# A change to a kernel

A Trainium2 kernel in Tile. Each change is traced through the code before it is run; then its result is given, and at the end why.

## The reference

~~~python
import numpy as np
import jax
import jax.numpy as jnp
def _softmax(x, axis=-1):
    return jax.nn.softmax(x, axis=axis)
def _gelu(x):
    return jax.nn.gelu(x, approximate=True)
def _silu(x):
    return jax.nn.silu(x)
def _sigmoid(x):
    return jax.nn.sigmoid(x)
def _layernorm(x, axis=-1, eps=1e-05):
    m = jnp.mean(x, axis=axis, keepdims=True)
    v = jnp.var(x, axis=axis, keepdims=True)
    return (x - m) / jnp.sqrt(v + eps)
def _scatter_add(tgt, idx, src, axis=0):
    return tgt.at[idx].add(src)
def _segment_sum(src, seg, n):
    return jax.ops.segment_sum(src, seg, n)
kernel_name = 'mk_sandwich_d1_jaxref_r4_a9de32'
def setup_inputs(seed: int=0):
    np.random.seed(seed)
    _w = jnp.asarray
    def _L0_attn_setup():
        import jax, jax.numpy as jnp
        import numpy as np
        B, S, D, H = (2, 512, 512, 16)
        HD = D // H
        SCALE = 1.0 / np.sqrt(D).astype(np.float32)
        key = jax.random.key(seed)
        k1, k2, k3 = jax.random.split(key, 3)
        x = jax.random.normal(k1, (B, S, D), dtype=jnp.float32)
        W_qkv = jax.random.normal(k2, (3 * D, D), dtype=jnp.float32) * (1.0 / np.sqrt(D))
        W_proj = jax.random.normal(k3, (D, D), dtype=jnp.float32) * (1.0 / np.sqrt(D))
        return {'x': x, 'W_qkv': W_qkv, 'W_proj': W_proj}
    _L0_attn_in = _L0_attn_setup()
    def _L0_ffn_setup():
        import jax, jax.numpy as jnp
        import numpy as np
        B, S, D = (2, 512, 512)
        MOE_D = 352
        E = 16
        K = 6
        ALPHA = 0.001
        def _moe_forward(x, gate_w, w_gate, w_up, w_down):
            b, s, d = x.shape
            T = b * s
            h = x.reshape(T, d)
            logits = h @ gate_w.T
            scores = jax.nn.softmax(logits.astype(jnp.float32), axis=-1)
            topk_w, topk_idx = jax.lax.top_k(scores, K)
            cw = jnp.zeros((T, E), jnp.float32)
            cw = cw.at[jnp.arange(T)[:, None], topk_idx].add(topk_w)
            y = jnp.zeros((T, d), x.dtype)
            for e in range(E):
                g = h @ w_gate[e].T
                u = h @ w_up[e].T
                out = jax.nn.silu(g) * u @ w_down[e].T
                y = y + cw[:, e:e + 1].astype(x.dtype) * out
            counts = jnp.sum(jax.nn.one_hot(topk_idx.reshape(b, s * K), E, dtype=jnp.float32), axis=1)
            ce = counts * (E / (s * K))
            scores_bse = scores.reshape(b, s, E)
            aux = jnp.mean(jnp.sum(ce * scores_bse.mean(axis=1), axis=1)) * ALPHA
            return (y.reshape(b, s, d), aux)
        key = jax.random.key(seed)
        ks = jax.random.split(key, 5)
        sd = 1.0 / np.sqrt(D)
        sm = 1.0 / np.sqrt(MOE_D)
        return {'x': jax.random.normal(ks[0], (B, S, D), jnp.float32), 'gate_w': jax.random.normal(ks[1], (E, D), jnp.float32) * sd, 'w_gate': jax.random.normal(ks[2], (E, MOE_D, D), jnp.float32) * sd, 'w_up': jax.random.normal(ks[3], (E, MOE_D, D), jnp.float32) * sd, 'w_down': jax.random.normal(ks[4], (E, D, MOE_D), jnp.float32) * sm}
    _L0_ffn_in = _L0_ffn_setup()
    _d = {'L0_attn_x': _L0_attn_in['x'], 'L0_attn_W_qkv': _L0_attn_in['W_qkv'], 'L0_attn_W_proj': _L0_attn_in['W_proj'], 'L0_ffn_gate_w': _L0_ffn_in['gate_w'], 'L0_ffn_w_gate': _L0_ffn_in['w_gate'], 'L0_ffn_w_up': _L0_ffn_in['w_up'], 'L0_ffn_w_down': _L0_ffn_in['w_down']}
    _x0 = _d['L0_attn_x']
    _d['L0_attn_x'] = jax.random.normal(jax.random.fold_in(jax.random.key(seed), 1), (1, 2048, 512), dtype=_x0.dtype)
    del _x0
    return _d
def reference(L0_attn_x, L0_attn_W_qkv, L0_attn_W_proj, L0_ffn_gate_w, L0_ffn_w_gate, L0_ffn_w_up, L0_ffn_w_down):
    def _L0_attn_ref(x, W_qkv, W_proj):
        import jax, jax.numpy as jnp
        import numpy as np
        B, S, D, H = (2, 512, 512, 16)
        HD = D // H
        SCALE = 1.0 / np.sqrt(D).astype(np.float32)
        b, s, d = x.shape
        qkv = x @ W_qkv.T
        q, k, v = jnp.split(qkv, 3, axis=-1)
        q = q.reshape(b, s, H, HD).transpose(0, 2, 1, 3)
        k = k.reshape(b, s, H, HD).transpose(0, 2, 1, 3)
        v = v.reshape(b, s, H, HD).transpose(0, 2, 1, 3)
        attn = jnp.einsum('bhqd,bhkd->bhqk', q, k) * SCALE
        causal = jnp.tril(jnp.ones((s, s), dtype=bool))
        attn = jnp.where(causal[None, None], attn, -jnp.inf)
        probs = jax.nn.softmax(attn, axis=-1)
        out = jnp.einsum('bhqk,bhkd->bhqd', probs, v)
        out = out.transpose(0, 2, 1, 3).reshape(b, s, d)
        return out @ W_proj.T
    def _L0_ffn_ref(x, gate_w, w_gate, w_up, w_down):
        import jax, jax.numpy as jnp
        import numpy as np
        B, S, D = (2, 512, 512)
        MOE_D = 352
        E = 16
        K = 6
        ALPHA = 0.001
        def _moe_forward(x, gate_w, w_gate, w_up, w_down):
            b, s, d = x.shape
            T = b * s
            h = x.reshape(T, d)
            logits = h @ gate_w.T
            scores = jax.nn.softmax(logits.astype(jnp.float32), axis=-1)
            topk_w, topk_idx = jax.lax.top_k(scores, K)
            cw = jnp.zeros((T, E), jnp.float32)
            cw = cw.at[jnp.arange(T)[:, None], topk_idx].add(topk_w)
            y = jnp.zeros((T, d), x.dtype)
            for e in range(E):
                g = h @ w_gate[e].T
                u = h @ w_up[e].T
                out = jax.nn.silu(g) * u @ w_down[e].T
                y = y + cw[:, e:e + 1].astype(x.dtype) * out
            counts = jnp.sum(jax.nn.one_hot(topk_idx.reshape(b, s * K), E, dtype=jnp.float32), axis=1)
            ce = counts * (E / (s * K))
            scores_bse = scores.reshape(b, s, E)
            aux = jnp.mean(jnp.sum(ce * scores_bse.mean(axis=1), axis=1)) * ALPHA
            return (y.reshape(b, s, d), aux)
        y, _aux = _moe_forward(x, gate_w, w_gate, w_up, w_down)
        return y
    x = L0_attn_x
    x = x + _layernorm(_L0_attn_ref(_layernorm(x, axis=-1), L0_attn_W_qkv, L0_attn_W_proj), axis=-1)
    x = x + _layernorm(_L0_ffn_ref(_layernorm(x, axis=-1), L0_ffn_gate_w, L0_ffn_w_gate, L0_ffn_w_up, L0_ffn_w_down), axis=-1)
    return x
_drawn_inputs = setup_inputs
def setup_inputs(seed=0):
    import zlib
    import numpy as np
    out = dict(_drawn_inputs(seed))
    spreads = {}
    factors = {}
    for name, (base, spread) in spreads.items():
        noise = np.random.default_rng([zlib.crc32(name.encode()), seed]).standard_normal(out[name].shape)
        drawn = base * np.exp(spread * noise) if base else spread * noise
        out[name] = jnp.asarray(drawn.astype(out[name].dtype))
    for name, factor in factors.items():
        out[name] = (out[name] * factor).astype(out[name].dtype)
    return out
~~~

## The kernel

This version passes the check below. Parts that the changes do not touch are left out, as marked.

~~~python
from contextlib import ExitStack
import concourse.bass as bass
import concourse.tile as tile
from concourse import mybir
from concourse.bass import ds, ts
from concourse.masks import make_causal_mask, make_identity
from concourse._compat import with_exitstack
F32 = mybir.dt.float32
F32R = mybir.dt.float32r
BF16 = mybir.dt.bfloat16
I32 = mybir.dt.int32
AF = mybir.ActivationFunctionType
ALU = mybir.AluOpType
AX = mybir.AxisListType
ET = mybir.EngineType
PSUM = bass.MemoryType.PSUM
DRAM = bass.MemoryType.DRAM
P = 128
EPS = 1e-5
TOPK = 6
NEG = -1e30
S, D, H, HD = 2048, 512, 16, 32
E, F = 16, 352
NT, NB, KC = S // P, S // 512, D // P
SCALE = float(D) ** -0.5
FCH = (128, 128, 96)
OFF_UP = KC * F
OFF_DN = 2 * KC * F
WCOL = OFF_DN + len(FCH) * D
NU = 111
# ... lines 31 to 36 stand in the diff
    tc: tile.TileContext,
    x: bass.AP,
    w_qkv: bass.AP,
    w_proj: bass.AP,
    gate_w: bass.AP,
    w_exp: bass.AP,
    out: bass.AP,
):
    nc = tc.nc
    V, A, G, T, SP = nc.vector, nc.scalar, nc.gpsimd, nc.tensor, nc.sync
# ... lines 47 to 52 stand in the diff
    G.memset(neg_half, -0.5)
    mask = const.tile([P, 512], F32, name="mask")
    G.memset(mask[:, : 3 * P], 0.0)
    make_causal_mask(nc, mask[:, 3 * P :], mask_val=NEG)
    ones32 = const.tile([P, HD], F32, name="ones32")
    G.memset(ones32, 1.0)
    onesb = const.tile([P, P], BF16, name="onesb")
    G.memset(onesb, 1.0)
    upper = const.tile([P, P], BF16, name="upper")
    G.memset(upper, 1.0)
    G.affine_select(
        out=upper, in_=upper, pattern=[[1, P]], compare_op=ALU.is_gt, fill=0.0, base=0, channel_multiplier=-1
    )
    desc = const.tile([P, E], F32, name="desc")
    G.iota(desc, pattern=[[-1, E]], base=E, channel_multiplier=0, allow_small_or_imprecise_dtypes=True)
    ebase = const.tile([P, E], F32, name="ebase")
    G.iota(ebase, pattern=[[S, E]], base=0, channel_multiplier=0, allow_small_or_imprecise_dtypes=True)
    tokid = const.tile([P, NT], F32, name="tokid")
    G.iota(tokid, pattern=[[P, NT]], base=0, channel_multiplier=1, allow_small_or_imprecise_dtypes=True)
    gw = const.tile([P, KC, E], F32, name="gw")
    sels = const.tile([P, NT + 1, E], BF16, name="sels")
    V.memset(sels[:, 0, :], 0.0)
    q2 = [[dram.tile([2, HD, 4, 512], F32, name=f"q2_{m}_{b}") for b in range(NB)] for m in range(KC)]
    k2 = [[dram.tile([2, HD, 4, 512], F32, name=f"k2_{m}_{b}") for b in range(NB)] for m in range(KC)]
    wsplit = [dram.tile([E * P, WCOL], F32, name=f"wsplit{k}") for k in range(2)]
    hn_d = dram.tile([S + P, D], F32, name="hn_d")
    x1_d = dram.tile([S, D], F32, name="x1_d")
# ... lines 80 to 98 stand in the diff
    def rstd_of(mv, n):
        ve = stat.tile([P, n], F32, tag=f"ve{n}", name="ve")
        V.tensor_scalar(ve, mv, EPS, None, ALU.add)
        rstd = stat.tile([P, n], F32, tag=f"rstd{n}", name="rstd")
        G.tensor_tensor(rstd, ve, neg_half[:, :n], ALU.pow)
        return rstd
    def stats(src, mv):
        st = stat.tile([P, V.BN_STATS_DIM], F32, tag="st", name="st")
        V.bn_stats(out=st, in_=src)
        V.bn_aggr(out=mv, in_=st)
    def mm3(ps, wh, wl, xh, xl, first, last):
# ... lines 110 to 115 stand in the diff
        wph = vpool.tile([P, KC, D], F32R, name="wph")
        wpl = vpool.tile([P, KC, D], F32R, name="wpl")
        spl = actx.enter_context(tc.tile_pool(name="spl", bufs=2))
        NJ = 8
        JW = WCOL // NJ
        jobs = [(e, j) for e in range(E) for j in range(NJ)]
        job_n = [0]
        def split_job():
            if not jobs:
                return
            e, j = jobs.pop(0)
            job_n[0] += 1
            raw = spl.tile([P, JW], F32, tag="raw", name="raw")
            SP.dma_start(out=raw, in_=w_exp[ts(e, P), ts(j, JW)])
            hi = spl.tile([P, JW], F32R, tag="hi", name="whi")
            lo = spl.tile([P, JW], F32R, tag="lo", name="wlo")
# ... lines 132 to 137 stand in the diff
            name="ps_at", bufs=3, space=PSUM
        ) as ps_at:
            wqh = wpool.tile([P, KC, 3 * D], F32R, name="wqh")
            wql = wpool.tile([P, KC, 3 * D], F32R, name="wql")
            for b in range(NB):
                xh = xtp.tile([P, KC, 512], F32R, tag="xh", name="xh")
                xl = xtp.tile([P, KC, 512], F32R, tag="xl", name="xl")
                mv = stat.tile([P, 4, 2], F32, tag="mv4", name="mv")
                xs = []
                for t in range(4):
                    xt = xa.tile([P, D], F32, tag="x", name="xt", bufs=5)
                    SP.dma_start(out=xt, in_=x[ts(4 * b + t, P), :])
                    stats(xt, mv[:, t, :])
                    xs.append(xt)
                rstd = rstd_of(mv[:, :, 1], 4)
                for t in range(4):
                    xn = xa.tile([P, D], F32, tag="xn", name="xn")
                    V.tensor_scalar(xn, xs[t], mv[:, t, 0:1], rstd[:, t : t + 1], ALU.subtract, ALU.mult)
                    tp = ps_at.tile([P, KC, P], F32, tag="t", name="tp")
                    for c in range(KC):
                        T.transpose(tp[:, c, :], xn[:, ts(c, P)], ident)
                    split(xh[:, :, ts(t, P)], xl[:, :, ts(t, P)], tp, V)
                if b == 0:
                    for n in range(3):
                        for c in range(KC):
                            raw = xa.tile([P, D], F32, tag="raw", name="raw", bufs=3)
                            A.dma_start(out=raw, in_=w_qkv[ts(c, P), ts(n, D)])
                            split(wqh[:, c, ts(n, D)], wql[:, c, ts(n, D)], raw, G if c % 2 else V)
                    A.dma_start(out=gw, in_=gate_w.rearrange("(c p) e -> p c e", p=P))
                for m in range(2 * KC):
                    ps = ps_a.tile([P, 512], F32, tag="mm", name="ps")
                    for c in range(KC):
                        mm3(ps, wqh[:, c, ts(m, P)], wql[:, c, ts(m, P)], xh[:, c, :], xl[:, c, :], c == 0, c == KC - 1)
                    hi = xa.tile([P, 512], F32R, tag="qhi", name="qhi")
                    lo = xa.tile([P, 512], F32R, tag="qlo", name="qlo")
                    split(hi, lo, ps, V)
                    dst, r = (q2[m][b], 0) if m < KC else (k2[m - KC][b], 1)
                    SP.dma_start(out=dst[r].rearrange("d h t -> h d t"), in_=hi.bitcast(F32))
                    SP.dma_start(out=dst[1 - r].rearrange("d h t -> h d t"), in_=lo.bitcast(F32))
                    split_job()
                for t in range(4):
                    ps = ps_a.tile([P, 512], F32, tag="mm", name="ps")
                    wv = slice(2 * D, 3 * D)
                    for c in range(KC):
# ... lines 182 to 187 stand in the diff
                        split(wph[:, c, :], wpl[:, c, :], raw, G)
        att = actx.enter_context(tc.tile_pool(name="att", bufs=1))
        fin = actx.enter_context(tc.tile_pool(name="fin", bufs=2))
        ps_s = actx.enter_context(tc.tile_pool(name="ps_s", bufs=2, space=PSUM))
        ps_t = actx.enter_context(tc.tile_pool(name="ps_t", bufs=3, space=PSUM))
# ... lines 193 to 199 stand in the diff
        def load_keys(hg, b):
            k = ka[ka_n[0] % NKA]
            ka_n[0] += 1
            src = k2[hg][b]
            SP.dma_start(out=k[0:64].bitcast(F32), in_=src.rearrange("r d h t -> (r d) h t"))
            SP.dma_start(out=k[64:96].bitcast(F32), in_=src[1])
            return k
        class Group:
            def __init__(self, n):
                self.n, self.qb, self.hg = n, n // 4, n % 4
# ... lines 210 to 229 stand in the diff
                                    ps[:, :w], q[0:96, h, ts(t, P)], self.keys[kc][0:96, h, :w], start=True, stop=True
                                )
                                m = self.mx[:, kc, 4 * h + t : 4 * h + t + 1]
                                if kc < qb:
                                    V.tensor_reduce(m, ps, AX.X, ALU.max)
                                else:
                                    junk = att.tile([P, 512], F32, tag="junk", name="junk", bufs=1)
                                    V.tensor_tensor_reduce(
                                        junk[:, :w], ps[:, :w], mask[:, 512 - w :], 1.0, NEG, ALU.add, ALU.max, m
                                    )
                            yield step
                def end():
                    nm = stat.tile([P, 16], F32, tag="nm", name="nm")
                    V.tensor_reduce(nm, self.mx.rearrange("p k x -> p x k"), AX.X, ALU.max, negate=True)
                    nm2 = stat.tile([P, 2, 16], F32R, tag="nm2", name="nm2")
                    V.tensor_copy(nm2[:, 0, :], nm)
                    V.tensor_tensor(nm2[:, 1, :], nm, nm2[:, 0, :].bitcast(F32), ALU.subtract)
                    tp = ps_m.tile([32, P], F32, tag="m", name="nmT")
                    T.transpose(tp, nm2.bitcast(F32).rearrange("p r x -> p (r x)"), ident)
                    nmT = stat.tile([32, P], F32R, tag="nmT", name="nmT")
                    A.copy(nmT, tp)
                    for r in range(2):
                        SP.dma_start(
                            out=q[96 + r : 97 + r].bitcast(F32).rearrange("o h (t c) -> o (h t) c", c=P),
                            in_=nmT[16 * r : 16 * r + 16, :].bitcast(F32),
                        )
                yield end
            def weigh(self):
                qb, hg, q = self.qb, self.hg, self.q
                nk = 4 * qb + 4
                self.o = ps_o.tile([P, 512], F32, tag="o", name="o")
                self.sums = ps_o.tile([P, 512], F32, tag="sums", name="sums")
                first_sum = [True]
                def expo(kt, h):
                    o = max(0, kt - 4 * qb) * P
                    n = 512 - o
                    ps = ps_t.tile([P, 512], F32, tag="st", name="st")
                    T.matmul(
                        ps[:, :n],
                        self.keys[kt // 4][0:98, h, ts(kt % 4, P)],
                        q[0:98, h, o:],
# ... lines 271 to 277 stand in the diff
                            out=p[:, :P],
                            in_=p[:, :P],
                            pattern=[[1, P]],
                            compare_op=ALU.is_ge,
                            fill=0.0,
                            base=0,
                            channel_multiplier=-1,
                        )
                    self.probs[kt, h] = p
                def values(kt):
                    o = max(0, kt - 4 * qb) * P
                    for h in range(4):
                        T.matmul(
                            self.o[ts(h, HD), o:],
                            vS[kt][:, (4 * hg + h) * HD : (4 * hg + h + 1) * HD],
                            self.probs[kt, h][:, : 512 - o],
                            start=(kt == 0),
                            stop=(kt == nk - 1),
                        )
                def sums(kt):
                    o = max(0, kt - 4 * qb) * P
                    if kt < 4 * qb:
                        if kt % 2 == 0:
# ... lines 301 to 308 stand in the diff
                    for h in range(4):
                        T.matmul(
                            self.sums[ts(h, HD), o:],
                            ones32,
                            src[h][:, : 512 - o],
                            start=first_sum[0],
                            stop=(kt == nk - 1),
                        )
                    first_sum[0] = False
                for kt in range(nk + 1):
                    if kt < nk:
                        yield lambda kt=kt: expo(kt, 0)
                        yield lambda kt=kt: expo(kt, 1)
                    if kt > 0:
                        yield lambda kt=kt: values(kt - 1)
                    if kt < nk:
                        yield lambda kt=kt: expo(kt, 2)
                        yield lambda kt=kt: expo(kt, 3)
                    if kt > 0:
                        yield lambda kt=kt: sums(kt - 1)
                        yield split_job
            def norm(self, ah, al):
                rs = fin.tile([P, 512], F32, tag="rs", name="rs", bufs=1)
                V.reciprocal(rs, self.sums)
                a = fin.tile([P, 512], F32, tag="a", name="a", bufs=1)
                V.tensor_tensor(a, self.o, rs, ALU.mult)
                split(ah[:, self.hg, :], al[:, self.hg, :], a, V)
        def finish(qb, ah, al):
            lgs = stat.tile([P, 4, E], F32, tag="lgs", name="lgs", bufs=2)
            def project(t):
                i = 4 * qb + t
                pj = ps_m.tile([P, D], F32, tag="m", name="pj")
                for c in range(KC):
                    mm3(pj, ah[:, c, ts(t, P)], al[:, c, ts(t, P)], wph[:, c, :], wpl[:, c, :], c == 0, c == KC - 1)
                xt = fin.tile([P, D], F32, tag="x", name="xt")
                SP.dma_start(out=xt, in_=x[ts(i, P), :])
                mv = stat.tile([P, 2], F32, tag="mv", name="mv")
                stats(pj, mv)
# ... lines 347 to 359 stand in the diff
            def route(t, hn):
                tp = ps_m.tile([P, KC, P], F32, tag="m", name="tp")
                for c in range(KC):
                    T.transpose(tp[:, c, :], hn[:, ts(c, P)], ident)
                hT = fin.tile([P, KC, P], F32, tag="hT", name="hT", bufs=1)
                A.copy(hT, tp)
                lg = ps_m.tile([P, E], F32, tag="m", name="lg")
                for c in range(KC):
                    T.matmul(lg, hT[:, c, :], gw[:, c, :], start=(c == 0), stop=(c == KC - 1))
                V.tensor_copy(lgs[:, t, :], lg)
            held = {}
            for t in range(4):
# ... lines 372 to 402 stand in the diff
                    i = 4 * qb + t
# ... lines 404 to 434 stand in the diff
                held["ent"] = ent, rowi
            yield choose
# ... lines 437 to 459 stand in the diff
        waiting = []
        for g in groups:
# ... lines 462 to 469 stand in the diff
                waiting = list(finish(g.qb, aTh, aTl))
        while jobs:
            split_job()
        for step in waiting:
            step()
    mp = ctx.enter_context(tc.tile_pool(name="moe", bufs=1))
    ring = [mp.tile([P, RING * WCOL], F32R, name=f"ring{k}") for k in range(2)]
    ut = mp.tile([P, 3], F32, name="ut")
    ids = mp.tile([P, P], I32, name="ids")
    wts = mp.tile([P, P], F32, name="wts")
    regs = mp.tile([1, 3 * P], I32, name="regs")
    for e in range(RING):
        for k in range(2):
            SP.dma_start(out=ring[k][:, e * WCOL : (e + 1) * WCOL].bitcast(F32), in_=wsplit[k][ts(e, P), :])
    with tc.tile_pool(name="tabs", bufs=1) as tp, tc.tile_pool(name="ps_u", bufs=1, space=PSUM) as ps_u:
        cnt = ps_u.tile([P, E], F32, name="cnt")
        T.matmul(cnt, onesb, sels[:, NT, :], start=True, stop=True)
        ci = tp.tile([P, E], I32, name="ci")
        V.tensor_scalar(ci, cnt, float(P - 1), None, ALU.add)
# ... lines 489 to 491 left out
        for s in (1, 2, 4, 8):
            nxt = tp.tile([P, E], F32, name=f"cum{s}")
            V.tensor_copy(nxt[:, :s], cum[:, :s])
            V.tensor_tensor(nxt[:, s:], cum[:, s:], cum[:, : E - s], ALU.add)
            cum = nxt
        uid = tp.tile([P, 1], F32, name="uid")
        G.iota(uid, pattern=[[0, 1]], base=0, channel_multiplier=1, allow_small_or_imprecise_dtypes=True)
        past = tp.tile([P, E], F32, name="past")
        V.tensor_scalar(past, cum, uid, None, ALU.is_le)
        eu = tp.tile([P, 1], F32, name="eu")
        V.tensor_reduce(eu, past, AX.X, ALU.add)
        V.tensor_tensor(past, past, cum, ALU.mult)
        first = tp.tile([P, 1], F32, name="first")
        V.tensor_reduce(first, past, AX.X, ALU.max)
        ju = tp.tile([P, 1], F32, name="ju")
        V.tensor_tensor(ju, uid, first, ALU.subtract)
        rb = tp.tile([P, 1], F32, name="rb")
        V.scalar_tensor_tensor(rb, eu, float(S // P), ju, ALU.mult, ALU.add)
        V.tensor_scalar(rb, rb, float(NTAB - 1), None, ALU.min)
# ... lines 511 to 522 stand in the diff
        V.tensor_scalar(c1[:, 2:3], eu, float(E), None, ALU.is_lt)
        V.tensor_tensor(ut[:, 2:3], c1[:, 0:1], c1[:, 1:2], ALU.mult)
        V.tensor_tensor(ut[:, 2:3], ut[:, 2:3], c1[:, 2:3], ALU.mult)
        em = tp.tile([P, 1], F32, name="em")
        V.tensor_scalar(em, eu, float(E - 1), None, ALU.min)
        V.tensor_scalar(ut[:, 0:1], em, float(P), None, ALU.mult)
        sl = tp.tile([P, 3], F32, name="sl")
        V.tensor_scalar(sl[:, 0:1], em, 4.0, None, ALU.is_ge)
        V.tensor_scalar(sl[:, 1:2], em, 8.0, None, ALU.is_ge)
        V.tensor_scalar(sl[:, 2:3], em, 12.0, None, ALU.is_ge)
        s3 = tp.tile([P, 1], F32, name="s3")
        V.tensor_reduce(s3, sl, AX.X, ALU.add)
        V.scalar_tensor_tensor(s3, s3, -4.0, em, ALU.mult, ALU.add)
        V.tensor_scalar(ut[:, 1:2], s3, float(WCOL), None, ALU.mult)
        rT = ps_u.tile([1, 3, P], F32, name="rT")
# ... lines 538 to 540 left out
        rv = rows.rearrange("u (s c) -> u c s", c=2)
# ... lines 542 to 545 left out
        A.copy(wts, idT[:, 1, :])
    with tc.tile_pool(name="un", bufs=3) as un, tc.tile_pool(name="ps_x", bufs=2, space=PSUM) as ps_x, tc.tile_pool(
        name="ps_g", bufs=3, space=PSUM
    ) as ps_g, tc.tile_pool(name="ps_h", bufs=1, space=PSUM) as ps_h, tc.tile_pool(
        name="ps_y", bufs=2, space=PSUM
    ) as ps_y:
        loads = []
        def load(u):
            row = SP.value_load(regs[0:1, u : u + 1], min_val=0, max_val=(E - 1) * P)
            slot = SP.value_load(regs[0:1, P + u : P + u + 1], min_val=0, max_val=(RING - 1) * WCOL)
            new = SP.value_load(regs[0:1, 2 * P + u : 2 * P + u + 1], min_val=0, max_val=1)
            loads.append(
                [
                    SP.dma_start(
                        out=ring[k][:, ds(slot, WCOL)].bitcast(F32),
                        in_=wsplit[k][ds(row, P), :],
# ... lines 562 to 567 left out
        def mm(u, ps, lhsT, rhs, start, stop):
            i = T.matmul(ps, lhsT, rhs, start=start, stop=stop)
            for ld in loads[u]:
                tc.add_manual_dep(
                    i.ins,
                    ld.ins.name,
                    mybir.DependencyInfo(mybir.DependencyClass.Sync, mybir.DependencyReason.DATA),
                    reason="the unit's weights",
                )
            for later in loads[u + 1 :]:
                for ld in later:
                    tc.declare_no_dep(i.ins, ld.ins, reason="another slot of the ring")
        def front(u):
            xg = un.tile([P, D], F32, tag="xg", name="xg")
            G.indirect_dma_start(
                out=xg[:, :],
                out_offset=None,
                in_=hn_d[:, :],
                in_offset=bass.IndirectOffsetOnAxis(ap=ids[:, u : u + 1], axis=0),
            )
            tp = ps_x.tile([P, KC, P], F32, name="xp")
            for c in range(KC):
                T.transpose(tp[:, c, :], xg[:, ts(c, P)], ident)
            xh = un.tile([P, KC, P], F32R, tag="xh", name="xh")
            xl = un.tile([P, KC, P], F32R, tag="xl", name="xl")
            split(xh, xl, tp, V)
            return xh, xl
        def hidden(u, xh, xl):
            slot = T.value_load(regs[0:1, P + u : P + u + 1], min_val=0, max_val=(RING - 1) * WCOL)
            gu = []
            for off in (0, OFF_UP):
                ps = ps_g.tile([P, 512], F32, tag="gu", name="gu")
                for c in range(KC):
                    for n, (a, k) in enumerate(((xh, 0), (xh, 1), (xl, 0))):
                        mm(
# ... lines 603 to 607 left out
                            c == KC - 1 and n == 2,
                        )
                gu.append(ps)
            sg = un.tile([P, F], F32, tag="sg", name="sg")
            A.activation(sg, gu[0][:, :F], AF.Silu)
# ... lines 613 to 615 left out
        def turn(slot, a):
            tp = ps_h.tile([P, 3, P], F32, name="ap")
            for n, m in enumerate(FCH):
# ... lines 619 to 624 left out
        def down(u, slot, ah, al):
            ps = ps_y.tile([P, D], F32, name="py")
            for n, m in enumerate(FCH):
                for j, (a, k) in enumerate(((ah, 0), (ah, 1), (al, 0))):
                    mm(
# ... lines 630 to 632 left out
                        ring[k][:m, ds(slot + (OFF_DN + n * D), D)],
# ... lines 634 to 636 left out
            yr = un.tile([P, D], F32, tag="yr", name="yr")
            A.activation(yr, ps, AF.Copy, scale=wts[:, u : u + 1])
            G.indirect_dma_start(
                out=y_d[:, :],
                out_offset=bass.IndirectOffsetOnAxis(ap=ids[:, u : u + 1], axis=0),
                in_=yr[:, :],
                in_offset=None,
                compute_op=ALU.add,
            )
        with tc.manual_schedule(engines={ET.SP, ET.PE}):
# ... lines 647 to 650 left out
            for u in range(NU):
# ... lines 652 to 654 left out
                if u + 2 < NU:
                    ahead.append(front(u + 2))
# ... lines 657 to 660 left out
    with tc.tile_pool(name="end", bufs=4) as end:
        for i in range(NT):
            x1 = end.tile([P, D], F32, tag="x1", name="x1")
            A.dma_start(out=x1, in_=x1_d[ts(i, P), :])
            yt = end.tile([P, D], F32, tag="yt", name="yt")
            SP.dma_start(out=yt, in_=y_d[ts(i, P), :])
            mv = stat.tile([P, 2], F32, tag="mv", name="mv")
            stats(yt, mv)
            rstd = rstd_of(mv[:, 1:2], 1)
            ln = end.tile([P, D], F32, tag="lny", name="lny")
            V.tensor_scalar(ln, yt, mv[:, 0:1], rstd, ALU.subtract, ALU.mult)
            V.tensor_tensor(ln, ln, x1, ALU.add)
            SP.dma_start(out=out[ts(i, P), :], in_=ln)
# ... lines 674 to 681 left out
):
# ... lines 683 to 686 left out
    def rows_in_chunks(w):
        e, r, n = w.shape
        return w.reshape(e, r // P, P, n).transpose(0, 2, 1, 3).reshape(e, P, -1)
    w_down = np.asarray(L0_ffn_w_down).transpose(0, 2, 1)
    padded = np.zeros((E, len(FCH) * P, D), w_down.dtype)
# ... lines 692 to 700 left out
    arrays = {
        "in_x": np.ascontiguousarray(x.reshape(x.shape[-2:])),
# ... lines 703 to 708 left out
    args = [
        nc.dram_tensor(name, a.shape, mybir.dt.from_np(a.dtype), kind="ExternalInput").ap()
        for name, a in arrays.items()
    ]
    args.append(nc.dram_tensor("out", arrays["in_x"].shape, F32, kind="ExternalOutput").ap())
# ... lines 714 to 716 left out
    return r.results[0]["out"].reshape(x.shape)
~~~

## The check

Each version is built for the chip and then run in the instruction-level simulator with its race detector on. The run must end, and the outputs must be finite and agree with the reference within bounds. A version can fail by a data race, a semaphore race, a deadlock, NaN or inf, wrong values, a read of memory that it has not written, or a refusal by the build. The simulator fills memory that was never written with NaN and refuses most reads of bytes that still belong to an earlier tile. Tile gives a tile its slot at its first write; tiles of one tag take their slots in the order in which the code first writes them, while other ready work may be reordered; a deadlock over slots is found when the kernel is built. The race detector takes semaphore waits and drains, with what follows from them, as order. Queue order serves between TensorE's matmuls and transposes, except in the row-tile case below; on another engine it does not order a compute instruction's write after an earlier compute instruction's read, whatever the distance. It also counts as data races, when nothing orders them, two engines on one PSUM bank and 32-partition quadrant, reads included; two matmuls from different row tiles of one tiling mode into one bank and quadrant; and two Pool instructions in which different Q7 cores both read or both write the same 16 partitions, the cores being counted from each operand's start partition. A wait on an engine's compute instruction covers its earlier compute instructions. Most reads of SBUF or PSUM bytes last written under another tensor's name are refused, padding included.

## Change 1, to the kernel above

~~~diff
--- before.py
+++ after.py
@@ -31,6 +31,9 @@
 RING = 4
 AHEAD = 3
 NKA = 5
+NQA = 3
+NP = 15
+S_END = 0.75
 @with_exitstack
 def attention_then_moe(
     ctx: ExitStack,
@@ -47,6 +50,7 @@
     dram = ctx.enter_context(tc.tile_pool(name="dram", bufs=1, space=DRAM))
     const = ctx.enter_context(tc.tile_pool(name="const", bufs=1))
     stat = ctx.enter_context(tc.tile_pool(name="stat", bufs=3))
+    once = ctx.enter_context(tc.tile_pool(name="once", bufs=1))
     ident = const.tile([P, P], F32, name="ident")
     make_identity(nc, ident)
     neg_half = const.tile([P, 4], F32, name="neg_half")
@@ -80,19 +84,6 @@
     y_d = dram.tile([S + P, D], F32, name="y_d")
     NTAB = E * (S // P) + 1
     tab_d = dram.tile([NTAB * P, 2], F32, name="tab_d")
-    with tc.tile_pool(name="init", bufs=1) as init:
-        zero = init.tile([P, D], F32, name="zero")
-        G.memset(zero, 0.0)
-        for i in range(NT + 1):
-            A.dma_start(out=y_d[ts(i, P), :], in_=zero)
-        A.dma_start(out=hn_d[S:, :], in_=zero)
-        padi = init.tile([P, NTAB], I32, name="padi")
-        G.iota(padi, pattern=[[1, NTAB]], base=0, channel_multiplier=NTAB)
-        V.tensor_scalar(padi, padi, P - 1, None, ALU.bitwise_and)
-        pad = init.tile([P, NTAB, 2], F32, name="pad")
-        V.memset(pad, 0.0)
-        V.tensor_scalar(pad[:, :, 0], padi, float(S), None, ALU.add)
-        A.dma_start(out=tab_d.rearrange("(p j) c -> p j c", p=P), in_=pad)
     def split(hi, lo, src, lo_engine):
         A.copy(hi, src)
         lo_engine.tensor_tensor(lo, src, hi.bitcast(F32), ALU.subtract)
@@ -110,6 +101,7 @@
         T.matmul(ps, wh, xh, start=first, stop=False)
         T.matmul(ps, wh, xl, start=False, stop=False)
         T.matmul(ps, wl, xh, start=False, stop=last)
+    scatters = []
     with ExitStack() as actx:
         vpool = actx.enter_context(tc.tile_pool(name="v", bufs=1))
         vS = [vpool.tile([P, D], F32, name=f"v{i}") for i in range(NT)]
@@ -132,6 +124,19 @@
             split(hi, lo, raw, G if job_n[0] % 2 else V)
             SP.dma_start(out=wsplit[0][ts(e, P), ts(j, JW)], in_=hi.bitcast(F32))
             SP.dma_start(out=wsplit[1][ts(e, P), ts(j, JW)], in_=lo.bitcast(F32))
+        def init_tables(init):
+            zero = init.tile([P, D], F32, name="zero")
+            G.memset(zero, 0.0)
+            for i in range(NT + 1):
+                A.dma_start(out=y_d[ts(i, P), :], in_=zero)
+            A.dma_start(out=hn_d[S:, :], in_=zero)
+            padi = init.tile([P, NTAB], I32, name="padi")
+            G.iota(padi, pattern=[[1, NTAB]], base=0, channel_multiplier=NTAB)
+            V.tensor_scalar(padi, padi, P - 1, None, ALU.bitwise_and)
+            pad = init.tile([P, NTAB, 2], F32, name="pad")
+            V.memset(pad, 0.0)
+            V.tensor_scalar(pad[:, :, 0], padi, float(S), None, ALU.add)
+            A.dma_start(out=tab_d.rearrange("(p j) c -> p j c", p=P), in_=pad)
         with tc.tile_pool(name="wq", bufs=1) as wpool, tc.tile_pool(name="xa", bufs=2) as xa, tc.tile_pool(
             name="xt", bufs=2
         ) as xtp, tc.tile_pool(name="ps_a", bufs=5, space=PSUM) as ps_a, tc.tile_pool(
@@ -182,6 +187,7 @@
                         mm3(ps, xh[:, c, ts(t, P)], xl[:, c, ts(t, P)], wqh[:, c, wv], wql[:, c, wv], c == 0, c == KC - 1)
                     A.copy(vS[4 * b + t], ps)
                 if b == 1:
+                    init_tables(wpool)
                     for c in range(KC):
                         raw = xa.tile([P, D], F32, tag="raw", name="raw", bufs=3)
                         A.dma_start(out=raw, in_=w_proj[ts(c, P), :])
@@ -193,7 +199,7 @@
         ps_o = actx.enter_context(tc.tile_pool(name="ps_o", bufs=1, space=PSUM))
         ps_m = actx.enter_context(tc.tile_pool(name="ps_m", bufs=1, space=PSUM))
         ka = [att.tile([P, 4, 512], F32R, name=f"ka{i}") for i in range(NKA)]
-        qa = [att.tile([P, 4, 512], F32R, name=f"qa{i}") for i in range(2)]
+        qa = [att.tile([P, 4, 512], F32R, name=f"qa{i}") for i in range(NQA)]
         for k in ka:
             V.memset(k[96:98, :, :].bitcast(F32), 1.0)
         ka_n = [0]
@@ -210,20 +216,22 @@
                 self.keys, self.probs = {}, {}
             def scores(self):
                 qb, hg = self.qb, self.hg
-                q = self.q = qa[self.n % 2]
+                q = self.q = qa[self.n % NQA]
                 def begin():
                     src = q2[hg][qb]
                     SP.dma_start(out=q[32:96].bitcast(F32), in_=src.rearrange("r d h t -> (r d) h t"))
                     SP.dma_start(out=q[0:32].bitcast(F32), in_=src[0])
                     self.mx = stat.tile([P, qb + 1, 16], F32, tag=f"mx{qb}", name="mx", bufs=2)
                     self.keys[0] = load_keys(hg, 0)
+                    if qb:
+                        self.keys[1] = load_keys(hg, 1)
                 yield begin
                 for kc in range(qb + 1):
                     for h in range(4):
                         for t in range(4):
                             def step(kc=kc, h=h, t=t):
-                                if kc not in self.keys:
-                                    self.keys[kc] = load_keys(hg, kc)
+                                if h == t == 0 and 0 < kc < qb:
+                                    self.keys[kc + 1] = load_keys(hg, kc + 1)
                                 w = 512 if kc < qb else (t + 1) * P
                                 ps = ps_s.tile([P, 512], F32, tag="s", name="s")
                                 T.matmul(
@@ -271,7 +279,7 @@
                         start=True,
                         stop=True,
                     )
-                    p = att.tile([P, 512], F32, tag="p", name="p", bufs=10)
+                    p = att.tile([P, 512], F32, tag="p", name="p", bufs=NP)
                     A.activation(p[:, :n], ps[:, :n], AF.Exp, scale=SCALE)
                     if kt >= 4 * qb:
                         G.affine_select(
@@ -301,8 +309,8 @@
                             return
                         src = []
                         for h in range(4):
-                            pp = att.tile([P, 512], F32, tag="pp", name="pp", bufs=5)
-                            G.tensor_tensor(pp, self.probs[kt - 1, h], self.probs[kt, h], ALU.add)
+                            pp = self.probs[kt - 1, h]
+                            G.tensor_tensor(pp, pp, self.probs[kt, h], ALU.add)
                             src.append(pp)
                     else:
                         src = [self.probs[kt, h] for h in range(4)]
@@ -347,13 +355,13 @@
                 rstd = rstd_of(mv[:, 1:2], 1)
                 ln = fin.tile([P, D], F32, tag="ln", name="ln")
                 V.tensor_scalar(ln, pj, mv[:, 0:1], rstd, ALU.subtract, ALU.mult)
-                x1 = fin.tile([P, D], F32, tag="x1", name="x1")
+                x1 = xt
                 G.tensor_tensor(x1, ln, xt, ALU.add)
                 SP.dma_start(out=x1_d[ts(i, P), :], in_=x1)
                 mv = stat.tile([P, 2], F32, tag="mv", name="mv")
                 stats(x1, mv)
                 rstd = rstd_of(mv[:, 1:2], 1)
-                hn = fin.tile([P, D], F32, tag="hn", name="hn")
+                hn = fin.tile([P, D], F32, tag="hn", name="hn", bufs=4)
                 V.tensor_scalar(hn, x1, mv[:, 0:1], rstd, ALU.subtract, ALU.mult)
                 SP.dma_start(out=hn_d[ts(i, P), :], in_=hn)
                 return hn
@@ -372,31 +380,32 @@
                 def one(t=t):
                     held[t] = project(t)
                 yield one
+            for t in range(4):
                 yield lambda t=t: route(t, held.pop(t))
             def choose():
-                nl = stat.tile([P, 4], F32, tag="nl", name="nl")
+                nl = once.tile([P, 4], F32, tag="nl", name="nl")
                 V.tensor_reduce(nl, lgs, AX.X, ALU.max)
-                dl = stat.tile([P, 4, E], F32, tag="dl", name="dl")
+                dl = once.tile([P, 4, E], F32, tag="dl", name="dl")
                 V.tensor_tensor(dl, lgs, nl.unsqueeze(2).to_broadcast([P, 4, E]), ALU.subtract)
-                ex = stat.tile([P, 4, E], F32, tag="ex", name="ex")
+                ex = once.tile([P, 4, E], F32, tag="ex", name="ex")
                 A.activation(ex, dl, AF.Exp)
-                es = stat.tile([P, 4], F32, tag="es", name="es")
+                es = once.tile([P, 4], F32, tag="es", name="es")
                 V.tensor_reduce(es, ex, AX.X, ALU.add)
-                er = stat.tile([P, 4], F32, tag="er", name="er")
+                er = once.tile([P, 4], F32, tag="er", name="er")
                 V.reciprocal(er, es)
-                sc = stat.tile([P, 4, E + 2], F32, tag="sc", name="sc")
+                sc = once.tile([P, 4, E + 2], F32, tag="sc", name="sc")
                 V.memset(sc[:, :, E:], -1.0)
                 V.tensor_tensor(sc[:, :, :E], ex, er.unsqueeze(2).to_broadcast([P, 4, E]), ALU.mult)
-                top = stat.tile([P, 4, 8], F32, tag="top", name="top")
-                rest = stat.tile([P, 4, E + 2], F32, tag="rest", name="rest")
+                top = once.tile([P, 4, 8], F32, tag="top", name="top")
+                rest = once.tile([P, 4, E + 2], F32, tag="rest", name="rest")
                 for t in range(4):
                     V.max(top[:, t, :], sc[:, t, :E])
                 V.memset(top[:, :, TOPK:], -1.0)
                 for t in range(4):
                     V.match_replace(rest[:, t, :], top[:, t, :], sc[:, t, :], -2.0)
-                sel = stat.tile([P, 4, E], F32, tag="sel", name="sel")
+                sel = once.tile([P, 4, E], F32, tag="sel", name="sel")
                 V.tensor_scalar(sel, rest[:, :, :E], -1.5, None, ALU.is_lt)
-                selb = stat.tile([P, 4, E], BF16, tag="selb", name="selb")
+                selb = once.tile([P, 4, E], BF16, tag="selb", name="selb")
                 V.tensor_copy(selb, sel)
                 pos = ps_m.tile([P, 4, E], F32, tag="m", name="pos")
                 for t in range(4):
@@ -404,31 +413,31 @@
                     T.matmul(pos[:, t, :], upper, selb[:, t, :], start=True, stop=False)
                     T.matmul(pos[:, t, :], onesb, sels[:, i, :], start=False, stop=True)
                     V.tensor_tensor(sels[:, i + 1, :], sels[:, i, :], selb[:, t, :], ALU.add)
-                row = stat.tile([P, 4, E], F32, tag="row", name="row")
+                row = once.tile([P, 4, E], F32, tag="row", name="row")
                 V.tensor_tensor(row, pos, ebase.unsqueeze(1).to_broadcast([P, 4, E]), ALU.add)
-                key = stat.tile([P, 4, E], F32, tag="key", name="key")
+                key = once.tile([P, 4, E], F32, tag="key", name="key")
                 V.tensor_tensor(key, sel, desc.unsqueeze(1).to_broadcast([P, 4, E]), ALU.mult)
-                key8 = stat.tile([P, 4, 8], F32, tag="key8", name="key8")
+                key8 = once.tile([P, 4, 8], F32, tag="key8", name="key8")
                 for t in range(4):
                     V.max(key8[:, t, :], key[:, t, :])
-                ent = stat.tile([P, 4, TOPK, 2], F32, tag="ent", name="ent")
-                rowi = stat.tile([P, 4, TOPK], I32, tag="rowi", name="rowi")
-                rowf = stat.tile([P, 4, TOPK], F32, tag="rowf", name="rowf")
+                ent = once.tile([P, 4, TOPK, 2], F32, tag="ent", name="ent")
+                rowi = once.tile([P, 4, TOPK], I32, tag="rowi", name="rowi")
+                rowf = once.tile([P, 4, TOPK], F32, tag="rowf", name="rowf")
                 for t in range(4):
                     i = 4 * qb + t
                     V.tensor_copy(ent[:, t, :, 0], tokid[:, i : i + 1].to_broadcast([P, TOPK]))
                     shape = [P, TOPK, E]
-                    eq = stat.tile(shape, F32, tag="eq", name="eq")
+                    eq = once.tile(shape, F32, tag="eq", name="eq")
                     V.tensor_tensor(
                         eq,
                         key8[:, t, :TOPK].unsqueeze(2).to_broadcast(shape),
                         desc.unsqueeze(1).to_broadcast(shape),
                         ALU.is_equal,
                     )
-                    pick = stat.tile(shape, F32, tag="pick", name="pick")
+                    pick = once.tile(shape, F32, tag="pick", name="pick")
                     V.tensor_tensor(pick, eq, row[:, t, :].unsqueeze(1).to_broadcast(shape), ALU.mult)
                     V.tensor_reduce(rowf[:, t, :], pick, AX.X, ALU.add)
-                    pick = stat.tile(shape, F32, tag="pick", name="pick")
+                    pick = once.tile(shape, F32, tag="pick", name="pick")
                     V.tensor_tensor(pick, eq, sc[:, t, :E].unsqueeze(1).to_broadcast(shape), ALU.mult)
                     V.tensor_reduce(ent[:, t, :, 1], pick, AX.X, ALU.add)
                 V.tensor_copy(rowi, rowf)
@@ -437,23 +446,24 @@
             def scatter(t):
                 ent, rowi = held["ent"]
                 for k in range(TOPK):
-                    G.indirect_dma_start(
+                    sc = G.indirect_dma_start(
                         out=tab_d[:, :],
                         out_offset=bass.IndirectOffsetOnAxis(ap=rowi[:, t, k : k + 1], axis=0),
                         in_=ent[:, t, k, :],
                         in_offset=None,
                     )
+                    for other in scatters:
+                        tc.declare_no_dep(sc.ins, other.ins, reason="every choice has its own row")
+                    scatters.append(sc)
             for t in range(4):
                 yield lambda t=t: scatter(t)
-        def merge(main, side):
-            main, side = list(main), list(side)
-            done = 0
-            for n, step in enumerate(main):
+        def merge(*streams):
+            events = []
+            for steps, start, stop in streams:
+                steps = list(steps)
+                events += [(start + (stop - start) * (n + 0.5) / len(steps), step) for n, step in enumerate(steps)]
+            for _, step in sorted(events, key=lambda ev: ev[0]):
                 step()
-                want = (n + 1) * len(side) // len(main)
-                while done < want:
-                    side[done]()
-                    done += 1
         groups = [Group(n) for n in range(16)]
         for step in groups[0].scores():
             step()
@@ -462,8 +472,8 @@
             if g.hg == 0:
                 aTh = att.tile([P, KC, 512], F32R, tag="aTh", name="aTh")
                 aTl = att.tile([P, KC, 512], F32R, tag="aTl", name="aTl")
-            side = list(groups[g.n + 1].scores()) if g.n < 15 else []
-            merge(g.weigh(), waiting + side)
+            after = groups[g.n + 1].scores() if g.n < 15 else []
+            merge((g.weigh(), 0, 1), (waiting, 0, 0.9), (after, 0, S_END))
             waiting = []
             g.norm(aTh, aTl)
             if g.hg == 3:
@@ -511,12 +521,19 @@
         rbi = tp.tile([P, 1], I32, name="rbi")
         V.tensor_copy(rbi, rb)
         rows = tp.tile([P, 2 * P], F32, name="rows")
-        G.indirect_dma_start(
+        got = G.indirect_dma_start(
             out=rows[:, :],
             out_offset=None,
             in_=tab_d.rearrange("(n s) c -> n (s c)", s=P),
             in_offset=bass.IndirectOffsetOnAxis(ap=rbi[:, 0:1], axis=0),
         )
+        for sc in scatters:
+            tc.add_manual_dep(
+                got.ins,
+                sc.ins.name,
+                mybir.DependencyInfo(mybir.DependencyClass.Sync, mybir.DependencyReason.DATA),
+                reason="all rows of the table",
+            )
         c1 = tp.tile([P, 3], F32, name="c1")
         V.tensor_scalar(c1[:, 0:1], ju, 0.0, None, ALU.is_equal)
         V.tensor_scalar(c1[:, 1:2], eu, float(RING), None, ALU.is_ge)
~~~

### Trace

1. The hunks in order:
   - Constants: `NQA = 3`, `NP = 15`, `S_END = 0.75`; `NKA = 5` is untouched.
   - New pool `once`, bufs=1.
   - The zero and table fills move into `init_tables(wpool)`, called at b == 1. They touch `y_d`, `hn_d`, `tab_d` and the new tags zero, padi and pad.
   - A list `scatters` is added.
   - `qa` grows to three tiles, indexed by `self.n % NQA`.
   - Key loads move earlier: blocks 0 and 1 in `begin`, block kc+1 at step kc. Both use ring `ka`.
   - Tag p has 15 slots and tag pp is gone; the pair sum is in place.
   - `x1 = xt`; hn has 4 slots; all projects come before all routes.
   - The tiles of `choose` move to `once`.
   - The scatters get `declare_no_dep`, and the gather gets manual Sync edges.
   - `merge` orders steps by fraction of span.

2. Space in the attention phase, in bytes:
   - `att`: ka 40960, qa 24576, aTh and aTl 16384, p 30720, junk 2048, together 114688.
   - `fin`: 11 slots of 2048, 22528.
   - `vpool` 49152; `spl` 6 x 2176 = 13056.
   - `const` about 4224; `stat` about 4576 with small tiles rounded to 32; `once` about 3488.
   - The sum is about 211712. The Trainium skill's SBUF page gives about 208 KiB usable, so it fits with about 1.2 KB spare.

   The projection phase adds only about 5 KB of init tiles to `wpool` and stays below this.

3. Do the moved fills still precede their readers? The first `hn_d` and `tab_d` uses come in `finish` and the first `y_d` use in the moe loop, all later in program order than b == 1. These are ordinary tile accesses, so the dependencies hold. `hn_d[S:]` is filled there too. Closed.

4. In-place sum: `G.tensor_tensor(pp, pp, self.probs[kt, h], ALU.add)` overwrites probs[kt-1, h]. Does any matmul still need the old value? With kt=1 the sum is issued in loop trip 2, while values(0) was issued in trip 1. values(1) reads only probs[1, h]. Elementwise Pool work keeps each core on its own 16 partitions. Peak use is kt=0, 1 and 2, 12 tiles, under 15. Closed. `G.tensor_tensor(x1, ln, xt, ALU.add)` is the same kind: `xt` has no later reader wanting the old value, and its operands are in SBUF.

5. Four hn tiles are held before the first route, and tag hn has 4 slots. Each `ps_m` tile is born and consumed inside one step, so interleaving does not hold it. In `once`, pick is written twice per t, each time after the previous reduce has read it. ent and rowi of qb are read by scatters that precede the next `choose`. No cycle over slots is visible.

6. Scatters: are unordered writes to `tab_d` disjoint? Each choice goes to row expert*S + pos, where pos counts earlier tokens of that expert, so rows differ. The gather gets a Sync edge to each scatter. The writes against the fill are not exempted: `declare_no_dep` names only scatter pairs.

7. Does `qa` still hold its data? Group n+1 writes slot (n+1)%3, and group n reads slot n%3. For n=12 and 13 the slots are 0 and 1, which differ. Closed.

8. Keys: `k = ka[ka_n[0] % NKA]` hands out five persistent tiles. Which blocks does a prefetch replace? Load counts per group are 1, 2, 3 and 4 for qb 0 to 3. Groups 0-3 take loads 0-3, groups 4-7 take 4-11, groups 8-11 take 12-23, and groups 12-15 take 24-39. Group 12 holds loads 24-27 in slots 4, 0, 1, 2. Group 13 block 0 is load 28, slot 3, free. Block 1 is load 29, slot 29 % 5 = 4, which is group 12's block 0.

9. When is load 29 issued relative to weigh of group 12? weigh has nk=16: 4 steps for kt=0, 7 each for kt=1..15, 3 for kt=16, so 112. scores of group 13 has 1+64+1 = 66. In `merge`, weigh step n sits at (n+0.5)/112, so expo(0,0) is at 0.0045 and expo(0,1) at 0.0134. The `begin` step sits at 0.75*0.5/66 = 0.0057. It therefore runs between them, and with qb=3 it executes `self.keys[1] = load_keys(hg, 1)`. After that expo(0,1), expo(0,2), expo(0,3) and all of kt=1..3 read `self.keys[0]`, the same tile, in later program order. Tile orders the reads after the DMA, so they see head group 1's tokens 512..1023 instead of head group 0's tokens 0..511.

10. Did the old code avoid this? Block 1 was loaded on demand at scores index 17. The old merge, with no waiting steps, reached it after 31 weigh steps, and block 0's last read is expo(3,3), index 23 (zero-based 22). Index 33 came after 58 steps, past block 1's last read near 51, and index 49 after 85, past 79. So five slots were enough only because of on-demand loading.

11. Other block transitions. Group 11 holds loads 21-23, slots 1, 2, 3. Group 12 block 2 is load 26, slot 1, issued at scores index 17, fraction 0.75*17.5/66 = 0.199. Group 11's expo(3,3) stands at 22.5/84 = 0.268, so the tail of block 0 there is also replaced. For groups 13 and 14 the pattern of step 9 repeats. Groups 4 to 7 use four slots between neighbours and are clean, for example loads 4, 5 against 6, 7.

12. Could the damage stay small? Rows 96-97 of every ka tile stay 1.0, so the subtracted maximum is still that of the right keys; it does not bound the logits of the wrong ones, but q.k times SCALE is small, so the exponentials stay finite. The logits are wrong for a quarter of the keys of queries 1536..2047 in head groups 0 to 2. Normalized inputs give q.k a spread of roughly sqrt(32), times SCALE about 0.25, so those weights move by tens of percent. The attention output is an average of random values and shifts by perhaps a tenth or more. `_layernorm` then amplifies it to unit scale, and expert choices can also flip. The error is finite and broad.

13. No unordered pair appears: the DMA into the slot waits for earlier reads, and the later reads wait for it. The bytes are read under the same tile's name, so no stale-tile refusal applies. The build appears to fit. The forecast is finite wrong outputs from the key ring being overwritten ahead of its last reads, certain for groups 12 to 14 since program order fixes it.

Verdict before the run: it gives wrong values (chance of passing: 4 in 100).

### Result

The version gave wrong values.

~~~text
output 0 (1, 2048, 512): relative error 2.792e-01 (under 2e-2 is asked for); farthest at (0, 1796, 242): -4.31874418258667 for 0.30628955364227295
~~~

## Trying a fix

Steps 8, 9 and 11 found it: the output differs by 2.792e-01, farthest at token 1796, inside their queries 1536..2047. With the persistent tiles handed out by `k = ka[ka_n[0] % NKA]`, a repair must issue each load after the replaced block's last read. Space forbids a sixth 8192-byte key tile, so the patch changes load timing and `S_END`.

~~~diff
--- before.py
+++ after.py
@@ -34,5 +34,5 @@
 NQA = 3
 NP = 15
-S_END = 0.75
+S_END = 1.0
 @with_exitstack
 def attention_then_moe(
@@ -224,6 +224,4 @@
                     self.mx = stat.tile([P, qb + 1, 16], F32, tag=f"mx{qb}", name="mx", bufs=2)
                     self.keys[0] = load_keys(hg, 0)
-                    if qb:
-                        self.keys[1] = load_keys(hg, 1)
                 yield begin
                 for kc in range(qb + 1):
@@ -231,5 +229,5 @@
                         for t in range(4):
                             def step(kc=kc, h=h, t=t):
-                                if h == t == 0 and 0 < kc < qb:
+                                if h == 3 and t == 1 and kc < qb:
                                     self.keys[kc + 1] = load_keys(hg, kc + 1)
                                 w = 512 if kc < qb else (t + 1) * P
~~~

Loads now sit at scores indices 14, 30 and 46, fractions 0.220, 0.462 and 0.705, after the replaced blocks' last reads at 0.201, 0.451 and 0.701. From group 11 to 12 they are 0.462 and 0.705 against 0.268 and 0.601. The narrowest margin is 0.004, but program order is fixed. Each load still precedes its block's scores by three steps. Space is unchanged; a second fault masked by the wrong values is the remaining risk. Chance of passing: 90 in 100.

The patched version passed the check.

The run confirms that later loads remove the wrong values; `S_END = 1.0` and the new `load_keys` condition were not tested apart, and the patched version was not run on a chip. The patch cures the fault in every printed transition and gives up most prefetch distance and the early end of the scores. "Space forbids" is too strong: putting `NQA` back to 2 would free 8192 bytes for a sixth key tile. That tile alone would not cure the fault: load 31 would then replace group 12's block 1 at 0.381, before its last read at 0.451.

## Why change 1 failed

The five `ka` tiles are allocated once and handed out by `k = ka[ka_n[0] % NKA]`, so nothing ties a load to the last use of the old contents. The deciding rule is this: Tile orders conflicting accesses to one tile in program order, and program order itself is wrong. A chip would compute the same wrong values. Before the change, on-demand loading and the old `merge` protected these lines.

The trace in hindsight. The forecast was right, by the real cause. Steps 8 and 9 decided it, and step 10's counts 31, 58 and 85 recount correctly. Step 10 is false in "only because of on-demand loading": the patched version loads three steps ahead of demand and passes with five tiles. On-demand loading was not enough either: with `S_END = 0.75` it would issue load 29 at 0.1989, before `expo(3, 3)` at 22.5/112 = 0.2009.

Step 12 is false in "wrong for a quarter of the keys". In groups 12 to 14 the next group's loads also replace block 1 at 0.199, before its first read at 25.5/112 = 0.228, and block 2 at 0.381, before 53.5/112 = 0.478. Blocks 0 to 2 are therefore wrong, apart from the read by `expo(0, 0)`.

Its scope "queries 1536..2047 in head groups 0 to 2" is too narrow. Group 9's third load, at 0.75·17.5/50 = 0.2625, precedes group 8's `expo(3, 3)` at 22.5/84 = 0.268; groups 9 and 10 are hit likewise. Group 11 loses the tail of block 0 to load 26, as step 11 says, and part of block 1 to load 27 (tile 2) at 0.381, before `expo(7, 3)` at 50.5/84 = 0.601, which step 11 missed. So queries 1024..1535 suffer too.

The result settles whether the tiles of step 2 fit: the build accepted them. The patched version keeps these tiles and passes with loads moved later, which bears out the cause.

To carry over. When a change moves prefetches or reorders interleaved steps over a hand-indexed ring of persistent tiles, compare each load's place in program order with the last read of the contents it replaces, for every neighbouring pair of groups.
